# A change to a kernel

A Trainium2 kernel in raw Bass for eight cores. Each change is traced through the code before it is run; then its result is given, and at the end why.

## The inputs

From the reference program:

~~~python
kernel_name = 'mk_decoder_preln_d1_seqx_r4_e43b97'
~~~

The reference program's inputs, by name, type and shape, before any split over the cores:

~~~text
x: float32 [16, 112, 512]
ctx_2048: float32 [16, 375, 512]
mask_BxS2_ik0: int32 [16, 375]
L0_attn_Wq: float32 [512, 512]
L0_attn_Wk: float32 [512, 512]
L0_attn_Wv: float32 [512, 512]
L0_attn_Wo: float32 [512, 512]
L0_attn_Wdown: float32 [32, 32]
L0_attn_Wup: float32 [32, 32]
L0_xattn_Wq: float32 [512, 512]
L0_xattn_bq: float32 [512]
L0_xattn_Wk: float32 [512, 512]
L0_xattn_bk: float32 [512]
L0_xattn_Wv: float32 [512, 512]
L0_xattn_bv: float32 [512]
L0_xattn_Wo: float32 [512, 512]
L0_xattn_bo: float32 [512]
L0_xattn_ln_gamma: float32 [512]
L0_xattn_ln_beta: float32 [512]
L0_xattn_residual_scale: float32 []
L0_ffn_W1: float32 [2048, 512]
L0_ffn_W2: float32 [512, 2048]
L0_ffn_W3: float32 [2048, 512]
~~~

## The kernel

This version passes the check below. Parts that the changes do not touch are left out, as marked.

~~~python
import math
from contextlib import ExitStack
import concourse.bass as bass
from concourse import mybir
F32 = mybir.dt.float32
F32R = mybir.dt.float32r
I32 = mybir.dt.int32
ALU = mybir.AluOpType
ACT = mybir.ActivationFunctionType
AX_X = mybir.AxisListType.X
CORES = 8
B, T, D = 16, 112, 512
NB = B // CORES
S = 375
H, DH = 16, 32
F = 2048
P = 128
KC = D // P
HQ = P // DH
PT = NB * T
QT = HQ * T
KT = 3
KP = S // KT
SE = S + 1
EPS = 1e-5
SCALE = float(DH) ** -0.5
CLIP = 50.0
TOP, BOTTOM = math.exp(CLIP), math.exp(-CLIP)
HC = 256
CHUNKS = F // HC
FT = F // P
HSCALE = float(F) ** -0.5
W2T = 4
PIECES = FT // W2T
UNITS = NB * HQ
TILES = NB * KT
TS = 5
ITEMS = [(j, c) for j, chunks in ((0, range(TS)), (1, range(TS - 1)), (0, range(TS, CHUNKS)), (1, range(TS - 1, CHUNKS))) for c in chunks]
LEVELS = [(width, j, n) for block in range(2) for j in range(NB)
          for width, n in ((2, 2 * block), (2, 2 * block + 1), (4, block)) + ((8, 0),) * block]
QUADS = (0, 2, 1, 3)
SLOT = {"wv": 1, "ctx0": 2, "xk": 3, "ctx1": 4, "wo": 6, "xv": 5, "xo": 0, "f0": 1, "f1": 3, "f2": 6, "f3": 2, "f4": 7, "f5": 4,
        "f6": 5, "f7": 0, "g0": 1, "g1": 3, "g2": 6, "g3": 2}
SPLITS = list(SLOT)
PLAIN = ["wq", "wk", "xq"]
SLOTS = 8
FREE = {"xo": (("q_ready", 2), ("k_ready", 2)), "f0": (("v_ready", 2),), "f1": (("ck_ready", 8),), "f2": (("y1_ready", 2),),
        "f3": (("cv_ready", 3),), "f4": (("cq_ready", 2),), "f5": (("cv_ready", 6),), "f6": (("cv_ready", 6),),
        "f7": (("y2_ready", 2),), "g0": (("rows_ready", TS + 1),), "g1": (("rows_ready", TS + 2),),
        "g2": (("rows_ready", TS + 3),), "g3": (("rows_ready", TS + 4),)}
LATE_SPLITS = {2: (("f5", 0),), 3: (("f5", 1),), 4: (("f6", 0),), 5: (("f6", 1),), 6: (("f7", 0),), 7: (("f7", 1), ("g0", 0)),
               8: (("g0", 1),), 9: (("g1", 0), ("g1", 1)), 10: (("g2", 0), ("g2", 1)), 12: (("g3", 0),), 14: (("g3", 1),)}
ROW_PARTS = ("wo", "xo")
WARM = (15, 1, 3)
def split_count(name, half):
    return 2 * SPLITS.index(name) + half + 1
def level_count(width, j, n):
    return 2 * LEVELS.index((width, j, n)) + 2
def f32(ap):
    return ap.bitcast(F32)
def three_pass(pe, out, w, m, start, stop, **kind):
    pe.matmul(out, w[0], m[0], start=start, stop=False, **kind)
    pe.matmul(out, w[0], m[1], start=False, stop=False, **kind)
    return pe.matmul(out, w[1], m[0], start=False, stop=stop, **kind)
def both(pair, *index):
    return [part[index] for part in pair]
SEMS = ("zeroed padded ones_done consts_done ident_in diag_in had_in small_in wide_in bo_in "
        "stats_done aggr_done veps_done rstd_done xn_done xt_ready x32_done xt_hi_done xt_lo_done "
        "folds_ready folds_done split_hi split_lo "
        "k_ready ks_done q_ready qraw_done qf_ready qs_done v_ready v_done "
        "ck_ready ck_done cv_ready cv_done "
# ... lines 72 to 77 left out
def build(nc, dram):
    with ExitStack() as scope:
        home = {}
        cursor = [nc.sbuf_base]
        def sb(name, shape, dt=F32):
            home[name] = -(-cursor[0] // 32) * 32
            cursor[0] = home[name] + 4 * math.prod(shape[1:])
            return nc.alloc_sbuf_tensor_at(name, shape, dt, offset=home[name])
        def over(name, first, at, shape, dt=F32):
            return nc.alloc_sbuf_tensor_at(name, shape, dt, offset=home[first] + 4 * at)
        def sem(name):
            return scope.enter_context(nc.semaphore(name))
        s = {n: sem(n) for n in SEMS}
        x_in = [sem(f"x_in_{j}") for j in range(NB)]
        arrived = {(n, h): sem(f"in_{n}_{h}") for n in PLAIN + SPLITS for h in range(2)}
        slots = [[sb(f"slot{n}_{part}", [P, KC * D], F32R) for part in ("hi", "lo")] for n in range(SLOTS)]
        raw = [over(f"raw{n}", f"slot{n}_lo", 0, [P, KC * D]) for n in range(SLOTS)]
        plain = {"wq": raw[0], "wk": over("wk_plain", "slot0_hi", 0, [P, KC * D]), "xq": raw[7]}
        x = sb("x", [T, NB, D])
        xn = sb("xn", [T, NB, D])
        xt = [sb(f"xt_{part}", [P, KC, PT], F32R) for part in ("hi", "lo")]
# ... lines 99 to 117 left out
        x32 = stage[:, 6080:6080 + KC * PT].rearrange("p (c n) -> p c n", c=KC)
# ... lines 119 to 130 left out
        hid = [over("hid_hi", "stage", 2 * FT * PT, [P, FT, PT], F32R), over("hid_lo", "stage", FT * PT, [P, FT, PT], F32R)]
# ... lines 132 to 134 left out
        bank = [scope.enter_context(nc.psum_tensor(f"bank{n}", [P, 512], F32)) for n in range(8)]
        def out_bank(j, pair):
            return bank[4 + 2 * j + pair]
# ... lines 138 to 143 left out
        def halves(name, half):
            src = raw[SLOT[name]]
            if name[:3] == "ctx":
                r = slice(2 * half, 2 * half + 2)
                return [a[:, 0:KC * SE].rearrange("p (c s) -> p c s", c=KC)[:, r, 0:S] for a in [src] + slots[SLOT[name]]]
            r = slice(half * KC * D // 2, (half + 1) * KC * D // 2)
            return [a[:, r] for a in [src] + slots[SLOT[name]]]
        block = scope.enter_context(nc.Block())
        @block.sync
        def _(sp):
            def load(name, parts=range(2)):
                for sem_name, value in FREE.get(name, ()):
                    sp.wait_ge(s[sem_name], value)
                for half in parts:
                    if name in ROW_PARTS:
                        src = dram[name].rearrange("(h r) (m n) -> r h m n", h=HQ, m=KC)
                        dst = raw[SLOT[name]][:].rearrange("p (h n) -> p h n", h=HQ)
                        two = slice(2 * half, 2 * half + 2)
                        for mt in range(KC):
                            sp.dma_start(dst[DH * mt:DH * (mt + 1), two], src[:, two, mt]).then_inc(arrived[name, half], 16)
                    elif name[:3] == "ctx":
                        src = dram[name].rearrange("p (c s) -> p c s", c=KC)[:, 2 * half:2 * half + 2]
                        sp.dma_start(halves(name, half)[0], src).then_inc(arrived[name, half], 16)
                    else:
                        n = KC * D // 2
                        dst = (plain[name] if name in PLAIN else raw[SLOT[name]])[:, half * n:(half + 1) * n]
                        sp.dma_start(dst, dram[name][:, half * n:(half + 1) * n]).then_inc(arrived[name, half], 16)
            for j in range(NB):
                sp.dma_start(x[:, j], dram["x"][:, j]).then_inc(x_in[j], 16)
            turns = [(name, half) for name in ("wq", "wk", "wv", "ctx0", "xk") for half in range(2)]
            for n, (name, half) in enumerate(turns):
                if n >= 2:
                    sp.wait_ge(arrived[turns[n - 2]], 16)
                load(name, (half,))
            for dst, name in ((bq[:], "bq"), (bk[:], "bk"), (mask[:], "mask")):
                sp.dma_start(dst, dram[name]).then_inc(s["small_in"], 16)
            sp.dma_start(rs[:], dram["rs"].to_broadcast([P, 1])).then_inc(s["small_in"], 16)
            load("ctx1")
            load("wo")
            load("xv")
            sp.dma_start(bv[:], dram["bv"].to_broadcast([KP, D])).then_inc(s["wide_in"], 16)
            load("xq")
            load("xo")
            sp.dma_start(bo, dram["bo"].to_broadcast([T, D])).then_inc(s["bo_in"], 16)
            sp.dma_start(had[:], dram["had"]).then_inc(s["had_in"], 16)
            sp.dma_start(gamma[:], dram["gamma"].to_broadcast([T, D])).then_inc(s["wide_in"], 16)
            sp.dma_start(beta[:], dram["beta"].to_broadcast([T, D])).then_inc(s["wide_in"], 16)
            for name in SPLITS[SPLITS.index("f0"):]:
                load(name)
            for j in range(NB):
                sp.wait_ge(s["out_ready"], j + 1)
                sp.dma_start(dram["out"][j], x[:, j]).then_inc(s["out_done"], 16)
            sp.wait_ge(s["out_done"], 16 * NB)
        @block.gpsimd
        def _(pool):
            inverted = [0]
            def inverse_deviation(r, j):
                inverted[0] += 1
                pool.wait_ge(s["aggr_done"], NB * r + j + 1)
                pool.tensor_tensor(veps[:, j:j + 1], mv[:, j, 1:2], eps[0:T, j:j + 1], ALU.add).then_inc(s["veps_done"], 1)
                pool.wait_ge(s["veps_done"], inverted[0])
                pool.tensor_tensor(rstd[:, j:j + 1], veps[:, j:j + 1], minus_half[0:T, j:j + 1], ALU.pow).then_inc(s["rstd_done"], 1)
            def normalise(u):
                pool.wait_ge(s["rtotal_done"], u + 1)
                pool.tensor_tensor(e[:, u % 4], e[:, u % 4], rtotal[:, u % 2].unsqueeze(2).to_broadcast([T, KC, T]),
                                   ALU.mult).then_inc(s["norm_done"], 1)
            def delta_scale(j):
                pool.wait_ge(s["yaggr_done"], j + 1)
                pool.tensor_scalar(ysc[:, j, 0:1], ymv[:, j, 1:2], rs2[0:T], EPS, ALU.mult, ALU.add).then_inc(s["ysc_step"], 1)
                pool.wait_ge(s["ysc_step"], 2 * j + 1)
                pool.tensor_tensor(ysc[:, j, 1:2], ysc[:, j, 0:1], minus_half[0:T, 0:1], ALU.pow).then_inc(s["ysc_step"], 1)
            def add_beta(j):
                pool.tensor_tensor(x[:, j], x[:, j], beta[:], ALU.add).then_inc(s["xb_done"], 1)
            pool.memset(ones[:], 1.0).then_inc(s["ones_done"], 1)
            pool.memset(down_bd, 0.0).then_inc(s["zeroed"], 1)
            pool.memset(up_bd, 0.0).then_inc(s["zeroed"], 1)
            pool.memset(eps[:], EPS).then_inc(s["consts_done"], 1)
            pool.memset(minus_half[:], -0.5).then_inc(s["consts_done"], 1)
            for n in range(NB):
                for part in context(n):
                    pool.memset(f32(part[:, :, S:SE]), 0.0).then_inc(s["padded"], 1)
            pool.wait_ge(s["consts_done"], 2)
            for j in range(NB):
                inverse_deviation(0, j)
            for u in range(UNITS):
                normalise(u)
            pool.wait_ge(s["wide_in"], 48)
            pool.wait_ge(s["rs_step"], 2)
            pool.tensor_scalar(gamma[:], gamma[:], rs[0:T], None, ALU.mult).then_inc(s["gamma_done"], 1)
            for j in range(NB):
                inverse_deviation(1, j)
            for j in range(NB):
                pool.wait_ge(s["xn_done"], NB + j + 1)
                add_beta(j)
            for j in range(NB):
                delta_scale(j)
                inverse_deviation(2, j)
        @block.tensor
        def _(pe):
            def split_ready(name, half=None):
                pe.wait_ge(s["split_lo"], split_count(name, 1 if half is None else half))
            def multiply_ones(times):
                for _ in range(times):
                    pe.matmul(bank[4][0:T, 0:T], ones[:], ones[:], start=True, stop=True)
            def transpose_x(r, j, out):
                pe.wait_ge(s["xn_done"], NB * r + j + 1)
                for c in range(KC):
                    last = pe.transpose(out[:, c * T:(c + 1) * T], xn[:, j, c * P:(c + 1) * P], ident[0:T, 0:T])
                last.then_inc(s["xt_ready"], 1)
            def project_plain(name, mts, out, ready):
                w = plain[name][:].rearrange("p (c d) -> p c d", c=KC)
                for c in range(KC):
                    if mts[0] == 0 and c % 2 == 0:
                        pe.wait_ge(arrived[name, c // 2], 16)
                    for o, mt in enumerate(mts):
                        last = pe.matmul(out[o // 2][:, o % 2 * PT:(o % 2 + 1) * PT], w[:, c, mt * P:(mt + 1) * P], x32[:, c],
                                         start=c == 0 and o % 2 == 0, stop=c == KC - 1, skip_group_check=True)
                        if c == KC - 1 and o % 2:
                            last.then_inc(s[ready], 1)
            def cross_query(j, out):
                w = plain["xq"][:].rearrange("p (c d) -> p c d", c=KC)
                for half in range(2):
                    pe.wait_ge(arrived["xq", half], 16)
                for mt in range(KC):
                    for c in range(KC):
                        last = pe.matmul(out[:, mt * T:(mt + 1) * T], w[:, c, mt * P:(mt + 1) * P], x32[:, c, j * T:(j + 1) * T],
                                         start=c == 0, stop=c == KC - 1)
                last.then_inc(s["cq_ready"], 1)
            def rows(name, j, out):
                w = weight(name)
                for c in range(KC):
                    last = three_pass(pe, out, both(xt, slice(None), c, slice(j * T, (j + 1) * T)), both(w, slice(None), c), c == 0, c == KC - 1)
                return last
            def context_keys(n, mt):
                w, ctx, out = weight("xk"), context(n), bank[4 + mt % 2]
                for c in range(KC):
                    last = three_pass(pe, out[:, 0:SE], both(w, slice(None), c, slice(mt * P, (mt + 1) * P)),
                                      both(ctx, slice(None), c), c == 0, c == KC - 1)
                last.then_inc(s["ck_ready"], 1)
            def context_values(n, kt, out):
                w, ctx = weight("xv"), context(n)
                for c in range(KC):
                    last = three_pass(pe, out[0:KP, :], both(ctx, slice(None), c, slice(kt * KP, (kt + 1) * KP)),
                                      both(w, slice(None), c), c == 0, c == KC - 1)
                last.then_inc(s["cv_ready"], 1)
# ... lines 289 to 312 left out
            def fold_outputs(j):
                pe.wait_ge(s["oraw_done"], j + 1)
                pe.matmul(bank[6 + j][:, 0:QT], fold_v[:], oraw[:, j], start=True, stop=True).then_inc(s["of_ready"], 1)
            def self_output(j, out):
                split_ready("wo")
                pe.wait_ge(s["ot_lo_done"], j + 1)
                rows("wo", j, out[0:T, :]).then_inc(s["y1_ready"], 1)
            def cross_scores(n):
                j, kt = n // KT, n % KT
                for mt in range(KC):
                    for h in range(HQ):
                        if mt == 0 and n:
                            pe.wait_ge(s["cexp_done"], HQ * (n - 1) + h + 1)
                        r = slice(DH * h, DH * (h + 1))
                        last = pe.matmul(bank[h][0:KP, mt * T:(mt + 1) * T], k2[r, j, mt, kt * KP:(kt + 1) * KP],
                                         q2[r, mt, j * T:(j + 1) * T], start=True, stop=True)
                        if mt == KC - 1:
                            last.then_inc(s["cs_ready"], 1)
            def cross_attend(n):
                j, kt = n // KT, n % KT
                for h in range(HQ):
                    out = out_bank(j, h // 2)
                    pe.wait_ge(s["clip_done"], HQ * n + h + 1)
                    for sums in range(2):
                        at = (2 * sums + h % 2) * T
                        for mt in range(KC):
                            head = mt * HQ + h
                            w = ones[:, 0:DH] if sums else v2[:, j, kt, head * DH:(head + 1) * DH]
                            last = pe.matmul(out[DH * mt:DH * (mt + 1), at:at + T], w, e2[:, n % 2, h, mt * T:(mt + 1) * T],
                                             start=kt == 0 and at == 0, stop=kt == KT - 1, skip_group_check=True)
                last.then_inc(s["cav_ready"], 1)
# ... lines 344 to 363 left out
            def turn(p):
                pe.wait_ge(s["rhf_done"], p + 1)
                if p >= 2:
                    pe.wait_ge(s["near_step"], 2 * (p - 1))
                for t in range(2):
                    last = pe.transpose(bank[4 + p % 2][:, t * T:(t + 1) * T], rows_h[:, p % 2, t * P:(t + 1) * P], ident[0:T, 0:T])
                last.then_inc(s["turned"], 1)
            def hadamard(p):
                pe.wait_ge(s["ht_done"], p + 1)
                pe.matmul(bank[4 + p % 2][:, PT:2 * PT], had[:], ht[:, p % 2], start=True, stop=True).then_inc(s["hd_ready"], 1)
            def down(j, quad, parts=range(4)):
                pe.wait_ge(s["hid_lo_done"], KC * j + QUADS.index(quad) + 1)
                for f in (4 * quad + part for part in parts):
                    group, t = f // 8, f % 8
                    name = f"g{t // 2}"
                    split_ready(name, group)
                    at = group * 2 * D + t % 2 * D
                    last = three_pass(pe, bank[6 + j][0:T, :], both(hid, slice(None), f, slice(j * T, (j + 1) * T)),
                                      [part[:, at:at + D] for part in slots[SLOT[name]]], f == 0, f == FT - 1)
                if quad == QUADS[-1]:
                    last.then_inc(s["y3_ready"], 1)
            pe.wait_ge(s["ones_done"], 1)
            multiply_ones(WARM[0])
            pe.wait_ge(s["ident_in"], 16)
            for j in range(NB):
                transpose_x(0, j, bank[6 + j])
                multiply_ones(WARM[1 + j])
            pe.wait_ge(s["x32_done"], 2)
            project_plain("wq", (0, 1, 2, 3), (bank[2], bank[3]), "q_ready")
            pe.wait_ge(s["diag_in"], 16 * 2 * HQ)
            pe.matmul(bank[5][:, 0:P], down_bd, down_bd, start=True, stop=True)
            pe.matmul(bank[5][:, P:2 * P], down_bd, up_bd, start=True, stop=True).then_inc(s["folds_ready"], 1)
            project_plain("wk", (0, 1), (bank[0],), "k_ready")
            pe.wait_ge(s["folds_done"], 2)
            for half in range(2):
                pe.wait_ge(s["qraw_done"], half + 1)
                pe.matmul(bank[6 + half][:, 0:2 * PT], fold_q[:], qraw[:, 2 * half:2 * half + 2].rearrange("p c n -> p (c n)"),
                          start=True, stop=True).then_inc(s["qf_ready"], 1)
            project_plain("wk", (2, 3), (bank[1],), "k_ready")
            split_ready("wv")
            pe.wait_ge(s["xt_lo_done"], 2)
            rows("wv", 0, bank[4][0:T, :]).then_inc(s["v_ready"], 1)
            pe.wait_ge(s["ks_done"], 2)
            pe.wait_ge(s["qs_done"], 2)
            scores(range(HQ))
            rows("wv", 1, bank[5][0:T, :]).then_inc(s["v_ready"], 1)
            pe.wait_ge(s["padded"], 2 * NB)
            split_ready("xk")
# ... lines 412 to 415 left out
            for u in range(UNITS):
# ... lines 417 to 424 left out
                else:
                    pe.wait_ge(*((s["ck_done"], 8) if u == 6 else (s["x1_done"], 1)))
                    context_values(0, u - 6, bank[5 - u % 2])
                attend(u)
# ... lines 429 to 437 left out
            context_values(0, 2, bank[5])
            fold_outputs(1)
            pe.wait_ge(s["cv_done"], 2)
            pe.wait_ge(s["x32_done"], 3)
            cross_query(0, bank[4])
            self_output(1, bank[6])
            pe.wait_ge(s["pt_done"], UNITS)
# ... lines 445 to 452 left out
            context_values(1, 1, bank[7])
            cross_scores(2)
            cross_attend(1)
            pe.wait_ge(s["x32_done"], 4)
            cross_query(1, bank[6])
            cross_attend(2)
            pe.wait_ge(s["cv_done"], 5)
# ... lines 460 to 470 left out
            pe.wait_ge(s["cexp_done"], HQ * TILES)
            pe.wait_ge(s["xt_lo_done"], 3)
            pe.wait_ge(s["had_in"], 16)
            for p in range(len(ITEMS)):
                if p == TS - 1:
                    transpose_x(2, 1, out_bank(1, 1))
                if p == TS:
                    pe.wait_ge(s["xt_lo_done"], 4)
                up_rows(p, range(2))
                if p >= 2:
# ... lines 481 to 487 left out
                if p >= 2:
                    hadamard(p - 1)
            last = len(ITEMS) - 1
            down(0, QUADS[0], (0, 1))
            turn(last)
            down(0, QUADS[0], (2, 3))
            hadamard(last)
            for quad in QUADS[1:]:
                down(0, quad)
            for quad in QUADS:
                down(1, quad)
        @block.scalar
        def _(act):
            def split_hi(name, half):
                src, hi, _ = halves(name, half)
                act.wait_ge(arrived[name, half], 16 * KC if name in ROW_PARTS else 16)
                act.activation(hi, src, ACT.Copy).then_inc(s["split_hi"], 1)
            def own_x_hi(j):
                act.wait_ge(s["x32_done"], j + 1)
                act.activation(xt[0][:, :, j * T:(j + 1) * T], x32[:, :, j * T:(j + 1) * T], ACT.Copy).then_inc(s["xt_hi_done"], 1)
            def raw_queries(half):
                act.wait_ge(s["q_ready"], half + 1)
                act.activation(qraw[:, 2 * half:2 * half + 2].rearrange("p c n -> p (c n)"), bank[2 + half][:, 0:2 * PT],
                               ACT.Copy).then_inc(s["qraw_done"], 1)
            def own_keys(half):
                act.wait_ge(s["k_ready"], half + 1)
                act.activation(ks[:, 2 * half:2 * half + 2].rearrange("p c n -> p (c n)"), bank[half][:, 0:2 * PT],
                               ACT.Copy).then_inc(s["ks_done"], 1)
            def own_queries(half):
                act.wait_ge(s["qf_ready"], half + 1)
                act.activation(qs[:, 2 * half:2 * half + 2].rearrange("p c n -> p (c n)"), bank[6 + half][:, 0:2 * PT],
                               ACT.Copy).then_inc(s["qs_done"], 1)
            def own_values(j):
                act.wait_ge(s["v_ready"], j + 1)
                act.activation(v[:, j], bank[4 + j][0:T, :], ACT.Copy).then_inc(s["v_done"], 1)
            def context_keys(i):
                n, mt = i // KC, i % KC
                act.wait_ge(s["ck_ready"], i + 1)
                act.activation(k2[:, n, mt], bank[4 + mt % 2][:, 0:SE], ACT.Identity, bias=bk[:, mt:mt + 1]).then_inc(s["ck_done"], 1)
            def exp(u):
                act.wait_ge(s["sub_done"], u + 1)
                act.activation(e[:, u % 4], e[:, u % 4], ACT.Exp, scale=SCALE).then_inc(s["exp_done"], 1)
# ... lines 530 to 545 left out
            def cross_query(j, src):
                act.wait_ge(s["cq_ready"], j + 1)
                for mt in range(KC):
                    last = act.activation(q2[:, mt, j * T:(j + 1) * T], src[:, mt * T:(mt + 1) * T], ACT.Identity, bias=bq[:, mt:mt + 1])
                last.then_inc(s["q2_done"], 1)
# ... lines 551 to 568 left out
            def rows_gate(p):
                act.wait_ge(s["rows_ready"], p + 1)
                if p >= 2:
                    act.wait_ge(s["rhf_done"], p - 1)
                act.activation(gs[:, p % 2], bank[p % 4][0:T, 0:HC], ACT.Silu).then_inc(s["rsilu_done"], 1)
            def turned(p):
                act.wait_ge(s["turned"], p + 1)
                if p >= 2:
                    act.wait_ge(s["hd_ready"], p - 1)
                act.activation(ht[:, p % 2], bank[4 + p % 2][:, 0:PT], ACT.Copy).then_inc(s["ht_done"], 1)
            def odd(p):
                j, c = ITEMS[p]
                act.wait_ge(s["hd_ready"], p + 1)
                act.activation(fly[1][:, 2 * c + 1, j * T:(j + 1) * T], bank[4 + p % 2][:, PT + T:2 * PT], ACT.Copy).then_inc(s["odd_done"], 1)
            def hidden_hi(j):
                act.wait_ge(s["fly_step"], level_count(8, j, 0))
                for quad in QUADS:
                    part = slice(4 * quad, 4 * quad + 4), slice(j * T, (j + 1) * T)
                    act.activation(hid[0][:, part[0], part[1]], fly[1][:, part[0], part[1]], ACT.Copy).then_inc(s["hid_hi_done"], 1)
            act.dma_start(ident[:], dram["ident"]).then_inc(s["ident_in"], 16)
            act.wait_ge(s["zeroed"], 2)
            for g in range(HQ):
                r = slice(DH * g, DH * g + DH)
                act.dma_start(down_bd[r, r], dram["wdown_t"]).then_inc(s["diag_in"], 16)
                act.dma_start(up_bd[r, r], dram["wup"]).then_inc(s["diag_in"], 16)
            for j in range(NB):
                own_x_hi(j)
            raw_queries(0)
            split_hi("wv", 0)
            raw_queries(1)
            split_hi("wv", 1)
            split_hi("ctx0", 0)
            own_keys(0)
            own_queries(0)
            own_queries(1)
            split_hi("ctx0", 1)
            own_keys(1)
            split_hi("xk", 0)
            split_hi("xk", 1)
            own_values(0)
            exp(0)
            exp(1)
            own_values(1)
            split_hi("ctx1", 0)
            act.wait_ge(s["small_in"], 64)
            context_keys(0)
# ... lines 615 to 667 left out
            for p in range(len(ITEMS)):
# ... lines 669 to 676 left out
                    turned(0)
                if p >= 2:
                    odd(p - 1)
                if p == 13:
                    hidden_hi(0)
                for name, half in LATE_SPLITS.get(p, ()):
                    split_hi(name, half)
# ... lines 684 to 687 left out
        def _(dve):
            def split_lo(name, half):
                src, hi, lo = halves(name, half)
                dve.wait_ge(s["split_hi"], split_count(name, half))
                dve.tensor_tensor(lo, src, f32(hi), ALU.subtract).then_inc(s["split_lo"], 1)
            def statistics(r, j):
                n = NB * r + j
                dve.bn_stats(st[:, j], x[:, j]).then_inc(s["stats_done"], 1)
                dve.wait_ge(s["stats_done"], n + 1)
                dve.memset(fence[:], 0.0)
                dve.bn_aggr(mv[:, j], st[:, j]).then_inc(s["aggr_done"], 1)
            def apply(r, j):
                dve.wait_ge(s["rstd_done"], NB * r + j + 1)
                dve.tensor_scalar(xn[:, j], x[:, j], mv[:, j, 0:1], rstd[:, j:j + 1], ALU.subtract, ALU.mult).then_inc(s["xn_done"], 1)
            def own_x(j):
                dve.wait_ge(s["xt_ready"], j + 1)
                dve.tensor_copy(x32[:, :, j * T:(j + 1) * T], bank[6 + j][:, 0:QT].rearrange("p (c t) -> p c t", c=KC)).then_inc(s["x32_done"], 1)
            def own_x_lo(j):
                dve.wait_ge(s["xt_hi_done"], j + 1)
                dve.tensor_tensor(xt[1][:, :, j * T:(j + 1) * T], x32[:, :, j * T:(j + 1) * T], f32(xt[0][:, :, j * T:(j + 1) * T]),
                                  ALU.subtract).then_inc(s["xt_lo_done"], 1)
            def x_lo(j):
                dve.wait_ge(s["xt_hi_done"], NB + j + 1)
                dve.tensor_tensor(xt[1][:, :, j * T:(j + 1) * T], out_bank(j, 1)[:, 0:QT].rearrange("p (c t) -> p c t", c=KC),
                                  f32(xt[0][:, :, j * T:(j + 1) * T]), ALU.subtract).then_inc(s["xt_lo_done"], 1)
            def context_values(i, src):
                dve.wait_ge(s["cv_ready"], i + 1)
                dve.tensor_tensor(v2[:, i // KT, i % KT], src[0:KP, :], bv[:], ALU.add).then_inc(s["cv_done"], 1)
            def from_maximum(u):
                scores = bank[u % HQ][0:T, 0:QT].rearrange("t (c k) -> t c k", c=KC)
# ... lines 718 to 720 left out
                if u >= 4:
                    dve.wait_ge(s["pt_ready"], u - 3)
                dve.tensor_tensor(e[:, u % 4], scores, mx[:, u % 2].unsqueeze(2).to_broadcast([T, KC, T]), ALU.subtract).then_inc(s["sub_done"], 1)
            def invert_total(u):
                dve.wait_ge(s["exp_done"], u + 1)
# ... lines 726 to 780 left out
            def near(p):
                j, c = ITEMS[p]
                a, b = bank[4 + p % 2][:, PT:PT + T], fly[1][:, 2 * c + 1, j * T:(j + 1) * T]
                dve.wait_ge(s["odd_done"], p + 1)
                dve.tensor_tensor(fly[0][:, 2 * c, j * T:(j + 1) * T], a, b, ALU.add).then_inc(s["near_step"], 1)
                dve.tensor_tensor(fly[0][:, 2 * c + 1, j * T:(j + 1) * T], a, b, ALU.subtract).then_inc(s["near_step"], 1)
            def level(width, j, n):
                before = LEVELS.index((width, j, n))
                f = slice(2 * width * n, 2 * width * (n + 1))
                src, dst = (fly[i][:, f, j * T:(j + 1) * T].rearrange("p (two s) t -> p two s t", two=2) for i in ((0, 1) if width != 4 else (1, 0)))
                if width == 2:
                    dve.wait_ge(s["near_step"], 2 * ITEMS.index((j, 2 * n + 1)) + 2)
                if before:
                    dve.wait_ge(s["fly_step"], 2 * before)
                dve.tensor_tensor(dst[:, 0], src[:, 0], src[:, 1], ALU.add).then_inc(s["fly_step"], 1)
                dve.tensor_tensor(dst[:, 1], src[:, 0], src[:, 1], ALU.subtract).then_inc(s["fly_step"], 1)
            def flies(p):
                near(p)
                j, c = ITEMS[p]
                if c % 2:
                    level(2, j, c // 2)
                if c % 4 == 3:
                    level(4, j, c // 4)
                if c == CHUNKS - 1:
                    level(8, j, 0)
            def hidden_lo(j):
                for i, quad in enumerate(QUADS):
                    part = slice(4 * quad, 4 * quad + 4), slice(j * T, (j + 1) * T)
                    dve.wait_ge(s["hid_hi_done"], KC * j + i + 1)
                    dve.tensor_tensor(hid[1][:, part[0], part[1]], fly[1][:, part[0], part[1]], f32(hid[0][:, part[0], part[1]]),
                                      ALU.subtract).then_inc(s["hid_lo_done"], 1)
            def add_ffn(j):
                dve.wait_ge(s["y3_ready"], j + 1)
                dve.tensor_tensor(x[:, j], bank[6 + j][0:T, :], x[:, j], ALU.add).then_inc(s["out_ready"], 1)
            for j in range(NB):
                dve.wait_ge(x_in[j], 16)
                statistics(0, j)
            for j in range(NB):
                apply(0, j)
            for j in range(NB):
                own_x(j)
            for j in range(NB):
                own_x_lo(j)
            dve.wait_ge(s["folds_ready"], 1)
            dve.tensor_copy(fold_q[:], bank[5][:, 0:P]).then_inc(s["folds_done"], 1)
            dve.tensor_copy(fold_v[:], bank[5][:, P:2 * P]).then_inc(s["folds_done"], 1)
# ... lines 827 to 917 left out
            for p in range(2, len(ITEMS)):
# ... lines 919 to 921 left out
                if p == 2:
                    flies(0)
                    apply(2, 1)
                if p == 14:
                    hidden_lo(0)
                flies(p - 1)
                for name, half in LATE_SPLITS.get(p, ()):
                    split_lo(name, half)
            flies(len(ITEMS) - 1)
            hidden_lo(1)
            for j in range(NB):
                add_ffn(j)
def layouts(i):
    import numpy as np
    def stationary(w):
        return w.T.reshape(KC, P, D).transpose(1, 0, 2).reshape(P, KC * D)
    def column(v):
        return v.reshape(KC, P).T
    def hidden(w):
        return w.T.reshape(KC, P, CHUNKS, HC).transpose(2, 1, 0, 3).reshape(CHUNKS, P, KC * HC)
    h = np.ones((1, 1), np.float32)
    while h.shape[0] < P:
        h = np.block([[h, h], [h, -h]])
    w1, w3 = hidden(i["L0_ffn_W1"]), hidden(i["L0_ffn_W3"])
    w2 = i["L0_ffn_W2"].T.reshape(2, PIECES, W2T // 2, P, D).transpose(1, 3, 0, 2, 4).reshape(PIECES, P, W2T * D)
    shared = {
        "wq": stationary(i["L0_attn_Wq"]), "wk": stationary(i["L0_attn_Wk"]), "wv": stationary(i["L0_attn_Wv"]),
        "wo": stationary(i["L0_attn_Wo"]), "wdown_t": i["L0_attn_Wdown"].T, "wup": i["L0_attn_Wup"],
        "xq": stationary(i["L0_xattn_Wq"]), "xk": stationary(i["L0_xattn_Wk"]), "xv": stationary(i["L0_xattn_Wv"]),
        "xo": stationary(i["L0_xattn_Wo"]), "bq": column(i["L0_xattn_bq"]), "bk": column(i["L0_xattn_bk"]),
        "bv": i["L0_xattn_bv"].reshape(1, D), "bo": i["L0_xattn_bo"].reshape(1, D), "gamma": i["L0_xattn_ln_gamma"].reshape(1, D),
        "beta": i["L0_xattn_ln_beta"].reshape(1, D), "rs": i["L0_xattn_residual_scale"].reshape(1, 1),
        "ident": np.eye(P, dtype=np.float32), "had": h,
    }
    for c in range(CHUNKS):
        shared[f"f{c}"] = np.concatenate([w1[c], w3[c]], axis=1)
    for p in range(PIECES):
        shared[f"g{p}"] = w2[p]
    cores = []
    for core in range(CORES):
        r = slice(core * NB, (core + 1) * NB)
        own = {"x": i["x"][r].transpose(1, 0, 2), "mask": i["mask_BxS2_ik0"][r].reshape(NB, KT, KP).transpose(2, 0, 1).reshape(KP, NB * KT)}
        for n in range(NB):
            own[f"ctx{n}"] = i["ctx_2048"][core * NB + n].T.reshape(KC, P, S).transpose(1, 0, 2).reshape(P, KC * S)
        cores.append({"in_" + n: np.ascontiguousarray(a) for n, a in {**shared, **own}.items()})
    return cores
def kernel(**inputs):
# ... lines 969 to 973 left out
    dram = {n[3:]: nc.dram_tensor(n, a.shape, mybir.dt.from_np(a.dtype), kind="ExternalInput").ap() for n, a in cores[0].items()}
    dram["out"] = nc.dram_tensor("out", (NB, T, D), F32, kind="ExternalOutput").ap()
# ... lines 976 to 979 left out
~~~

## The check

Each version is built for the chip and then run in the instruction-level simulator with its race detector on. The run must end, and the outputs must be finite and agree with the reference within bounds. A version can fail by a data race, a semaphore race, a deadlock, NaN or inf, wrong values, a read of memory that it has not written, or a refusal by the build. The simulator fills memory that was never written with NaN and refuses most reads of bytes that still belong to an earlier tile.

## Change 1, to the kernel above

~~~diff
--- before.py
+++ after.py
@@ -39,17 +39,16 @@
 LEVELS = [(width, j, n) for block in range(2) for j in range(NB)
           for width, n in ((2, 2 * block), (2, 2 * block + 1), (4, block)) + ((8, 0),) * block]
 QUADS = (0, 2, 1, 3)
-SLOT = {"wv": 1, "ctx0": 2, "xk": 3, "ctx1": 4, "wo": 6, "xv": 5, "xo": 0, "f0": 1, "f1": 3, "f2": 6, "f3": 2, "f4": 7, "f5": 4,
+SLOT = {"wk": 7, "wv": 1, "ctx0": 2, "xk": 3, "ctx1": 4, "wo": 6, "xv": 5, "xo": 0, "f0": 1, "f1": 3, "f2": 6, "f3": 2, "f4": 7, "f5": 4,
         "f6": 5, "f7": 0, "g0": 1, "g1": 3, "g2": 6, "g3": 2}
 SPLITS = list(SLOT)
-PLAIN = ["wq", "wk", "xq"]
 SLOTS = 8
-FREE = {"xo": (("q_ready", 2), ("k_ready", 2)), "f0": (("v_ready", 2),), "f1": (("ck_ready", 8),), "f2": (("y1_ready", 2),),
+FREE = {"xq": (("k_ready", 2),), "xo": (("q_ready", 2),), "f0": (("v_ready", 2),), "f1": (("ck_ready", 8),), "f2": (("y1_ready", 2),),
         "f3": (("cv_ready", 3),), "f4": (("cq_ready", 2),), "f5": (("cv_ready", 6),), "f6": (("cv_ready", 6),),
         "f7": (("y2_ready", 2),), "g0": (("rows_ready", TS + 1),), "g1": (("rows_ready", TS + 2),),
         "g2": (("rows_ready", TS + 3),), "g3": (("rows_ready", TS + 4),)}
 LATE_SPLITS = {2: (("f5", 0),), 3: (("f5", 1),), 4: (("f6", 0),), 5: (("f6", 1),), 6: (("f7", 0),), 7: (("f7", 1), ("g0", 0)),
-               8: (("g0", 1),), 9: (("g1", 0), ("g1", 1)), 10: (("g2", 0), ("g2", 1)), 12: (("g3", 0),), 14: (("g3", 1),)}
+               8: (("g0", 1),), 9: (("g1", 0), ("g1", 1)), 10: (("g2", 0),), 11: (("g2", 1),), 12: (("g3", 0),), 14: (("g3", 1),)}
 ROW_PARTS = ("wo", "xo")
 WARM = (15, 1, 3)
 def split_count(name, half):
@@ -65,7 +64,7 @@
 def both(pair, *index):
     return [part[index] for part in pair]
 SEMS = ("zeroed padded ones_done consts_done ident_in diag_in had_in small_in wide_in bo_in "
-        "stats_done aggr_done veps_done rstd_done xn_done xt_ready x32_done xt_hi_done xt_lo_done "
+        "stats_done aggr_done veps_done rstd_done xn_done xt_ready x32_done wq_hi wq_lo xt_hi_done xt_lo_done "
         "folds_ready folds_done split_hi split_lo "
         "k_ready ks_done q_ready qraw_done qf_ready qs_done v_ready v_done "
         "ck_ready ck_done cv_ready cv_done "
@@ -89,10 +88,11 @@
             return scope.enter_context(nc.semaphore(name))
         s = {n: sem(n) for n in SEMS}
         x_in = [sem(f"x_in_{j}") for j in range(NB)]
-        arrived = {(n, h): sem(f"in_{n}_{h}") for n in PLAIN + SPLITS for h in range(2)}
+        arrived = {(n, h): sem(f"in_{n}_{h}") for n in SPLITS + ["xq"] for h in range(2)}
+        wq_in = [sem(f"in_wq_{c}") for c in range(KC)]
         slots = [[sb(f"slot{n}_{part}", [P, KC * D], F32R) for part in ("hi", "lo")] for n in range(SLOTS)]
         raw = [over(f"raw{n}", f"slot{n}_lo", 0, [P, KC * D]) for n in range(SLOTS)]
-        plain = {"wq": raw[0], "wk": over("wk_plain", "slot0_hi", 0, [P, KC * D]), "xq": raw[7]}
+        xq = raw[7][:].rearrange("p (c d) -> p c d", c=KC)
         x = sb("x", [T, NB, D])
         xn = sb("xn", [T, NB, D])
         xt = [sb(f"xt_{part}", [P, KC, PT], F32R) for part in ("hi", "lo")]
@@ -166,14 +166,17 @@
                         sp.dma_start(halves(name, half)[0], src).then_inc(arrived[name, half], 16)
                     else:
                         n = KC * D // 2
-                        dst = (plain[name] if name in PLAIN else raw[SLOT[name]])[:, half * n:(half + 1) * n]
+                        dst = raw[7 if name == "xq" else SLOT[name]][:, half * n:(half + 1) * n]
                         sp.dma_start(dst, dram[name][:, half * n:(half + 1) * n]).then_inc(arrived[name, half], 16)
             for j in range(NB):
                 sp.dma_start(x[:, j], dram["x"][:, j]).then_inc(x_in[j], 16)
-            turns = [(name, half) for name in ("wq", "wk", "wv", "ctx0", "xk") for half in range(2)]
+            for c in range(KC):
+                if c:
+                    sp.wait_ge(x_in[0] if c == 1 else x_in[1] if c == 2 else wq_in[0], 16)
+                sp.dma_start(raw[0][:, c * D:(c + 1) * D], dram["wq"][:, c * D:(c + 1) * D]).then_inc(wq_in[c], 16)
+            turns = [(name, half) for name in ("wk", "wv", "ctx0", "xk") for half in range(2)]
             for n, (name, half) in enumerate(turns):
-                if n >= 2:
-                    sp.wait_ge(arrived[turns[n - 2]], 16)
+                sp.wait_ge(wq_in[n + 1] if n < 3 else arrived[turns[n - 3]], 16)
                 load(name, (half,))
             for dst, name in ((bq[:], "bq"), (bk[:], "bk"), (mask[:], "mask")):
                 sp.dma_start(dst, dram[name]).then_inc(s["small_in"], 16)
@@ -190,10 +193,10 @@
             sp.dma_start(beta[:], dram["beta"].to_broadcast([T, D])).then_inc(s["wide_in"], 16)
             for name in SPLITS[SPLITS.index("f0"):]:
                 load(name)
-            for j in range(NB):
-                sp.wait_ge(s["out_ready"], j + 1)
-                sp.dma_start(dram["out"][j], x[:, j]).then_inc(s["out_done"], 16)
-            sp.wait_ge(s["out_done"], 16 * NB)
+            for n, (j, d) in enumerate(((0, slice(0, D)), (1, slice(0, HC)), (1, slice(HC, D)))):
+                sp.wait_ge(s["out_ready"], n + 1)
+                sp.dma_start(dram["out"][j][:, d], x[:, j, d]).then_inc(s["out_done"], 16)
+            sp.wait_ge(s["out_done"], 16 * 3)
         @block.gpsimd
         def _(pool):
             inverted = [0]
@@ -250,23 +253,30 @@
                 for c in range(KC):
                     last = pe.transpose(out[:, c * T:(c + 1) * T], xn[:, j, c * P:(c + 1) * P], ident[0:T, 0:T])
                 last.then_inc(s["xt_ready"], 1)
-            def project_plain(name, mts, out, ready):
-                w = plain[name][:].rearrange("p (c d) -> p c d", c=KC)
+            def project(name, mts, out, ready):
+                w = [part[:].rearrange("p (c d) -> p c d", c=KC) for part in slots[0 if name == "wq" else SLOT[name]]]
                 for c in range(KC):
-                    if mts[0] == 0 and c % 2 == 0:
-                        pe.wait_ge(arrived[name, c // 2], 16)
-                    for o, mt in enumerate(mts):
-                        last = pe.matmul(out[o // 2][:, o % 2 * PT:(o % 2 + 1) * PT], w[:, c, mt * P:(mt + 1) * P], x32[:, c],
-                                         start=c == 0 and o % 2 == 0, stop=c == KC - 1, skip_group_check=True)
-                        if c == KC - 1 and o % 2:
-                            last.then_inc(s[ready], 1)
+                    if name == "wq":
+                        pe.wait_ge(s["wq_lo"], c + 1)
+                    elif mts[0] == 0 and c % 2 == 0:
+                        split_ready(name, c // 2)
+                    for low in range(2):
+                        if name == "wq" and c == 0:
+                            pe.wait_ge(s["xt_lo_done" if low else "xt_hi_done"], NB)
+                        for o, mt in enumerate(mts):
+                            at, m = out[o // 2][:, o % 2 * PT:(o % 2 + 1) * PT], slice(mt * P, (mt + 1) * P)
+                            first, done = c == 0 and low == 0 and o % 2 == 0, c == KC - 1 and low == 1
+                            last = pe.matmul(at, w[0][:, c, m], xt[low][:, c], start=first, stop=done, skip_group_check=True)
+                            if not low:
+                                pe.matmul(at, w[1][:, c, m], xt[0][:, c], start=False, stop=False, skip_group_check=True)
+                            if done and o % 2:
+                                last.then_inc(s[ready], 1)
             def cross_query(j, out):
-                w = plain["xq"][:].rearrange("p (c d) -> p c d", c=KC)
                 for half in range(2):
                     pe.wait_ge(arrived["xq", half], 16)
                 for mt in range(KC):
                     for c in range(KC):
-                        last = pe.matmul(out[:, mt * T:(mt + 1) * T], w[:, c, mt * P:(mt + 1) * P], x32[:, c, j * T:(j + 1) * T],
+                        last = pe.matmul(out[:, mt * T:(mt + 1) * T], xq[:, c, mt * P:(mt + 1) * P], x32[:, c, j * T:(j + 1) * T],
                                          start=c == 0, stop=c == KC - 1)
                 last.then_inc(s["cq_ready"], 1)
             def rows(name, j, out):
@@ -371,15 +381,16 @@
             def hadamard(p):
                 pe.wait_ge(s["ht_done"], p + 1)
                 pe.matmul(bank[4 + p % 2][:, PT:2 * PT], had[:], ht[:, p % 2], start=True, stop=True).then_inc(s["hd_ready"], 1)
-            def down(j, quad, parts=range(4)):
+            def down(j, quad, parts=range(4), d=slice(0, D)):
                 pe.wait_ge(s["hid_lo_done"], KC * j + QUADS.index(quad) + 1)
                 for f in (4 * quad + part for part in parts):
                     group, t = f // 8, f % 8
                     name = f"g{t // 2}"
                     split_ready(name, group)
                     at = group * 2 * D + t % 2 * D
-                    last = three_pass(pe, bank[6 + j][0:T, :], both(hid, slice(None), f, slice(j * T, (j + 1) * T)),
-                                      [part[:, at:at + D] for part in slots[SLOT[name]]], f == 0, f == FT - 1)
+                    last = three_pass(pe, bank[6 + j][0:T, d], both(hid, slice(None), f, slice(j * T, (j + 1) * T)),
+                                      [part[:, at + d.start:at + d.stop] for part in slots[SLOT[name]]], f == 0, f == FT - 1,
+                                      skip_group_check=True)
                 if quad == QUADS[-1]:
                     last.then_inc(s["y3_ready"], 1)
             pe.wait_ge(s["ones_done"], 1)
@@ -388,20 +399,18 @@
             for j in range(NB):
                 transpose_x(0, j, bank[6 + j])
                 multiply_ones(WARM[1 + j])
-            pe.wait_ge(s["x32_done"], 2)
-            project_plain("wq", (0, 1, 2, 3), (bank[2], bank[3]), "q_ready")
+            project("wq", (0, 1, 2, 3), (bank[2], bank[3]), "q_ready")
             pe.wait_ge(s["diag_in"], 16 * 2 * HQ)
             pe.matmul(bank[5][:, 0:P], down_bd, down_bd, start=True, stop=True)
             pe.matmul(bank[5][:, P:2 * P], down_bd, up_bd, start=True, stop=True).then_inc(s["folds_ready"], 1)
-            project_plain("wk", (0, 1), (bank[0],), "k_ready")
+            project("wk", (0, 1), (bank[0],), "k_ready")
             pe.wait_ge(s["folds_done"], 2)
             for half in range(2):
                 pe.wait_ge(s["qraw_done"], half + 1)
                 pe.matmul(bank[6 + half][:, 0:2 * PT], fold_q[:], qraw[:, 2 * half:2 * half + 2].rearrange("p c n -> p (c n)"),
                           start=True, stop=True).then_inc(s["qf_ready"], 1)
-            project_plain("wk", (2, 3), (bank[1],), "k_ready")
+            project("wk", (2, 3), (bank[1],), "k_ready")
             split_ready("wv")
-            pe.wait_ge(s["xt_lo_done"], 2)
             rows("wv", 0, bank[4][0:T, :]).then_inc(s["v_ready"], 1)
             pe.wait_ge(s["ks_done"], 2)
             pe.wait_ge(s["qs_done"], 2)
@@ -438,7 +447,7 @@
             context_values(0, 2, bank[5])
             fold_outputs(1)
             pe.wait_ge(s["cv_done"], 2)
-            pe.wait_ge(s["x32_done"], 3)
+            pe.wait_ge(s["x32_done"], 1)
             cross_query(0, bank[4])
             self_output(1, bank[6])
             pe.wait_ge(s["pt_done"], UNITS)
@@ -453,7 +462,7 @@
             context_values(1, 1, bank[7])
             cross_scores(2)
             cross_attend(1)
-            pe.wait_ge(s["x32_done"], 4)
+            pe.wait_ge(s["x32_done"], 2)
             cross_query(1, bank[6])
             cross_attend(2)
             pe.wait_ge(s["cv_done"], 5)
@@ -494,8 +503,10 @@
             hadamard(last)
             for quad in QUADS[1:]:
                 down(0, quad)
-            for quad in QUADS:
+            for quad in QUADS[:-1]:
                 down(1, quad)
+            for half in range(2):
+                down(1, QUADS[-1], d=slice(half * HC, (half + 1) * HC))
         @block.scalar
         def _(act):
             def split_hi(name, half):
@@ -503,8 +514,12 @@
                 act.wait_ge(arrived[name, half], 16 * KC if name in ROW_PARTS else 16)
                 act.activation(hi, src, ACT.Copy).then_inc(s["split_hi"], 1)
             def own_x_hi(j):
-                act.wait_ge(s["x32_done"], j + 1)
-                act.activation(xt[0][:, :, j * T:(j + 1) * T], x32[:, :, j * T:(j + 1) * T], ACT.Copy).then_inc(s["xt_hi_done"], 1)
+                act.wait_ge(s["xt_ready"], j + 1)
+                act.activation(xt[0][:, :, j * T:(j + 1) * T], bank[6 + j][:, 0:QT].rearrange("p (c t) -> p c t", c=KC),
+                               ACT.Copy).then_inc(s["xt_hi_done"], 1)
+            def query_weight_hi(c):
+                act.wait_ge(wq_in[c], 16)
+                act.activation(slots[0][0][:, c * D:(c + 1) * D], raw[0][:, c * D:(c + 1) * D], ACT.Copy).then_inc(s["wq_hi"], 1)
             def raw_queries(half):
                 act.wait_ge(s["q_ready"], half + 1)
                 act.activation(qraw[:, 2 * half:2 * half + 2].rearrange("p c n -> p (c n)"), bank[2 + half][:, 0:2 * PT],
@@ -591,24 +606,30 @@
                 r = slice(DH * g, DH * g + DH)
                 act.dma_start(down_bd[r, r], dram["wdown_t"]).then_inc(s["diag_in"], 16)
                 act.dma_start(up_bd[r, r], dram["wup"]).then_inc(s["diag_in"], 16)
-            for j in range(NB):
-                own_x_hi(j)
+            query_weight_hi(0)
+            own_x_hi(0)
+            own_x_hi(1)
+            query_weight_hi(1)
+            query_weight_hi(2)
+            query_weight_hi(3)
+            split_hi("wk", 0)
+            split_hi("wk", 1)
             raw_queries(0)
+            raw_queries(1)
             split_hi("wv", 0)
-            raw_queries(1)
-            split_hi("wv", 1)
-            split_hi("ctx0", 0)
             own_keys(0)
             own_queries(0)
             own_queries(1)
+            split_hi("wv", 1)
+            own_keys(1)
+            split_hi("ctx0", 0)
             split_hi("ctx0", 1)
-            own_keys(1)
+            own_values(0)
             split_hi("xk", 0)
             split_hi("xk", 1)
-            own_values(0)
+            own_values(1)
             exp(0)
             exp(1)
-            own_values(1)
             split_hi("ctx1", 0)
             act.wait_ge(s["small_in"], 64)
             context_keys(0)
@@ -677,7 +698,7 @@
                     turned(0)
                 if p >= 2:
                     odd(p - 1)
-                if p == 13:
+                if p == 14:
                     hidden_hi(0)
                 for name, half in LATE_SPLITS.get(p, ()):
                     split_hi(name, half)
@@ -699,13 +720,14 @@
             def apply(r, j):
                 dve.wait_ge(s["rstd_done"], NB * r + j + 1)
                 dve.tensor_scalar(xn[:, j], x[:, j], mv[:, j, 0:1], rstd[:, j:j + 1], ALU.subtract, ALU.mult).then_inc(s["xn_done"], 1)
-            def own_x(j):
-                dve.wait_ge(s["xt_ready"], j + 1)
-                dve.tensor_copy(x32[:, :, j * T:(j + 1) * T], bank[6 + j][:, 0:QT].rearrange("p (c t) -> p c t", c=KC)).then_inc(s["x32_done"], 1)
             def own_x_lo(j):
                 dve.wait_ge(s["xt_hi_done"], j + 1)
-                dve.tensor_tensor(xt[1][:, :, j * T:(j + 1) * T], x32[:, :, j * T:(j + 1) * T], f32(xt[0][:, :, j * T:(j + 1) * T]),
-                                  ALU.subtract).then_inc(s["xt_lo_done"], 1)
+                dve.tensor_tensor(xt[1][:, :, j * T:(j + 1) * T], bank[6 + j][:, 0:QT].rearrange("p (c t) -> p c t", c=KC),
+                                  f32(xt[0][:, :, j * T:(j + 1) * T]), ALU.subtract).then_inc(s["xt_lo_done"], 1)
+            def query_weight_lo(c):
+                dve.wait_ge(s["wq_hi"], c + 1)
+                dve.tensor_tensor(slots[0][1][:, c * D:(c + 1) * D], raw[0][:, c * D:(c + 1) * D], f32(slots[0][0][:, c * D:(c + 1) * D]),
+                                  ALU.subtract).then_inc(s["wq_lo"], 1)
             def x_lo(j):
                 dve.wait_ge(s["xt_hi_done"], NB + j + 1)
                 dve.tensor_tensor(xt[1][:, :, j * T:(j + 1) * T], out_bank(j, 1)[:, 0:QT].rearrange("p (c t) -> p c t", c=KC),
@@ -801,26 +823,29 @@
                     level(2, j, c // 2)
                 if c % 4 == 3:
                     level(4, j, c // 4)
-                if c == CHUNKS - 1:
-                    level(8, j, 0)
-            def hidden_lo(j):
-                for i, quad in enumerate(QUADS):
+            def hidden_lo(j, parts=range(4)):
+                for i in parts:
+                    quad = QUADS[i]
                     part = slice(4 * quad, 4 * quad + 4), slice(j * T, (j + 1) * T)
                     dve.wait_ge(s["hid_hi_done"], KC * j + i + 1)
                     dve.tensor_tensor(hid[1][:, part[0], part[1]], fly[1][:, part[0], part[1]], f32(hid[0][:, part[0], part[1]]),
                                       ALU.subtract).then_inc(s["hid_lo_done"], 1)
-            def add_ffn(j):
-                dve.wait_ge(s["y3_ready"], j + 1)
-                dve.tensor_tensor(x[:, j], bank[6 + j][0:T, :], x[:, j], ALU.add).then_inc(s["out_ready"], 1)
+            def add_ffn(j, count, d):
+                dve.wait_ge(s["y3_ready"], count)
+                dve.tensor_tensor(x[:, j, d], bank[6 + j][0:T, d], x[:, j, d], ALU.add).then_inc(s["out_ready"], 1)
             for j in range(NB):
                 dve.wait_ge(x_in[j], 16)
                 statistics(0, j)
             for j in range(NB):
                 apply(0, j)
-            for j in range(NB):
-                own_x(j)
-            for j in range(NB):
-                own_x_lo(j)
+            query_weight_lo(0)
+            own_x_lo(0)
+            own_x_lo(1)
+            query_weight_lo(1)
+            query_weight_lo(2)
+            query_weight_lo(3)
+            split_lo("wk", 0)
+            split_lo("wk", 1)
             dve.wait_ge(s["folds_ready"], 1)
             dve.tensor_copy(fold_q[:], bank[5][:, 0:P]).then_inc(s["folds_done"], 1)
             dve.tensor_copy(fold_v[:], bank[5][:, P:2 * P]).then_inc(s["folds_done"], 1)
@@ -922,15 +947,20 @@
                 if p == 2:
                     flies(0)
                     apply(2, 1)
+                flies(p - 1)
+                if p == 13:
+                    level(8, 0, 0)
                 if p == 14:
-                    hidden_lo(0)
-                flies(p - 1)
+                    hidden_lo(0, range(2))
                 for name, half in LATE_SPLITS.get(p, ()):
                     split_lo(name, half)
+            hidden_lo(0, range(2, 4))
             flies(len(ITEMS) - 1)
+            level(8, 1, 0)
             hidden_lo(1)
-            for j in range(NB):
-                add_ffn(j)
+            add_ffn(0, 1, slice(0, D))
+            for half in range(2):
+                add_ffn(1, half + 2, slice(half * HC, (half + 1) * HC))
 def layouts(i):
     import numpy as np
     def stationary(w):
~~~

### Trace

1. The diff, hunk by hunk.
- `SLOT` gains `"wk": 7`, first in `SPLITS`; `PLAIN` goes; `FREE` gates `xq` on `k_ready` 2 and `xo` on `q_ready` 2; `g2` half 1 moves to p=11.
- New semaphores `wq_hi`, `wq_lo` and four `wq_in`; `in_wq_0/1` go from `arrived`; `xq` is a view of `raw[7]`.
- `wq` loads in four pieces into `raw[0]`; the `turns` waits change.
- Output goes in three DMAs, `out_ready` 1 to 3, `out_done` 48.
- `project` becomes three F32R passes over `slots` and `xt`; the `x32_done` waits fall by 2 and an `xt_lo_done` wait goes.
- `down` takes a column slice `d`; the last quad of j=1 runs in two halves of `bank[7]`.
- ACT: `own_x_hi` reads `bank[6+j]`, `query_weight_hi` is added, the early order changes, `hidden_hi(0)` moves to p=14.
- DVE: `own_x` goes, `own_x_lo` reads PSUM, `query_weight_lo` is added, `level(8)` moves, `hidden_lo(0)` is split, `add_ffn` takes column halves.

2. Do split counts match issue order? `split_count("wk",0)` = 1, `("wk",1)` = 2, `("wv",0)` = 3, `("wv",1)` = 4, ctx0 5 and 6, xk 7 and 8. ACT issues wk0, wk1, wv0, wv1, ctx0 0/1, xk 0/1, ctx1 in that order. DVE issues the wk pair before the unseen part. `LATE_SPLITS` 10 then 11 keeps g2 half 0 before half 1. Counts agree.

3. Loading. `wq` piece 1 waits `x_in[0]`, piece 2 `x_in[1]`, piece 3 `wq_in[0]`. Turns n=0, 1, 2 wait `wq_in[1]`, `[2]`, `[3]`; n=3 waits `arrived["wk",0]`; n=7 (xk half 1) waits `arrived` of `turns[4]`, ctx0 half 0. Each is one DMA of 16, so a wait for 16 means all its data landed. Every wait names an earlier DMA, so no cycle arises here.

4. Who fills the `wq` operands? `query_weight_hi(c)` waits `wq_in[c]` and writes `slots[0][0]` columns `c*D:(c+1)*D`. `query_weight_lo(c)` waits `wq_hi` c+1 and rewrites `raw[0]` in place as `slots[0][1]`, the same address. PE waits `wq_lo` c+1 before reading either part. At c=0 it also waits `xt_hi_done` 2, then `xt_lo_done` 2 before the low pass. All operands are written before their first read.

5. Accumulation in `project`. For wq, c=0, low=0, o=0 starts bank 2 and clears its written bits; the `w[1]` matmul adds. o=1 has no start, so its clear columns are overwritten; its `w[1]` matmul adds. o=2 starts bank 3 likewise. At c=3, low=1, o=1 and o=3 each give one `q_ready`, total 2. wk gives one `k_ready` per call. The Trainium skill's PSUM page states that matmuls without the first flag overwrite clear bits and add on set ones, so the sums are right.

6. Can `xq` or `xo` land over live weights? `xq` overwrites `slot7_lo` after `k_ready` 2, which follows the last wk matmul. `xo` overwrites `slot0_lo` after `q_ready` 2, the last wq matmul; its high split follows its arrival. `k_ready` needs nothing SP issues after the `xq` wait. Both are ordered.

7. Bank 6 and 7 at the start. ACT `own_x_hi(0)` reads bank 6 after `xt_ready` 1; DVE `own_x_lo(0)` waits `xt_hi_done` 1. While DVE reads bank 6, ACT may read bank 7: different banks. PE rewrites banks 6 and 7 for `fold_q` only after `xt_lo_done` 2. Clean.

8. Does the ACT order close a cycle? `raw_queries` needs wq; `own_keys(0)` needs `k_ready` 1, hence wk splits already issued; `own_queries` needs `folds_done` 2, which DVE gives after the wk splits. `own_keys(1)` needs the second wk call, after the query folds. `own_values(0)` needs wv splits, already issued on ACT; the DVE part sits in left-out lines. `own_values(1)` needs `ks_done` 2 and `qs_done` 2, both issued earlier. No cycle appears in printed lines.

9. `x32_done`. The two `own_x` increments go and the waits drop 3 to 1 and 4 to 2. The remaining writer is in left-out lines, so its own wait cannot be checked. The removed `xt_lo_done` wait before `rows("wv", 0, ...)` is covered by the one inside `project("wq", ...)`, earlier in the PE stream.

10. Butterfly order. `ITEMS` places j=0, c=7 at p=11 and j=1, c=4 at p=12. At loop p=12, `flies(11)` runs `level(4,0,1)`; at p=13, `flies(12)` has even c, then `level(8,0,0)` follows, matching `LEVELS`. At p=14, `flies(13)` starts `level(2,1,2)`. The last is `flies(15)`, then `level(8,1,0)`. ACT's `hidden_hi(0)` at p=14 needs only DVE's p=13 work, whose `odd(12)` ACT issued at p=13. `hidden_lo(0, range(2,4))` precedes `flies(15)`; PE's first `down(0, 0)` needs only `hid_lo_done` 1. No stall.

11. The tail. PE runs `for half in range(2): down(1, QUADS[-1], d=...)`. Each call has quad 3, f = 12 to 15, three matmuls each, into `bank[7][0:112, d]`. `down(0, 3)` makes `y3_ready` 1; half 0 makes it 2; half 1 makes it 3. Start was given only at f=0, so the sums stay correct.

12. What holds half 1 against the reader of half 0? DVE `add_ffn(1, 2, slice(0, HC))` does `dve.wait_ge(s["y3_ready"], count)` with count 2, then reads `bank[6 + j][0:T, d]`, that is bank 7, columns 0 to 255. PE, after the increment to 2, goes straight to half 1. Its only waits are `hid_lo_done` (KC + 4 = 8, already met for half 0) and `split_ready` of g2 and g3, group 1, also already met. It then writes bank 7, columns 256 to 511, with 12 matmuls. No wait on `out_ready` or any DVE semaphore stands between.

13. Is disjointness by column enough? The Trainium skill's PSUM page says a TensorE write and a VectorE read of one bank and quadrant at once collide, disjoint columns included, and asks for ordering by bank rather than address. Partitions 0 to 111 are shared by both. Twelve 256-column F32R matmuls outlast the start of a 256-column DVE read, so overlap is expected. In the old tail the single `y3_ready` per j came after all writes to that bank, so this pairing is new.

14. Could another line order it? `add_ffn(0, 1, ...)` reads bank 6 and may delay DVE if it starts late, but PE is already well into j=1 by then; bank 6 closed long before. After `hidden_lo(1)`, DVE has only the three `add_ffn` calls, so it is idle at `y3_ready` 2. Nothing separates the two accesses.

15. Remaining: the output DMAs wait `out_ready` 1, 2, 3 and read exactly the columns added, with `out_done` 48 matching three. Semaphores grow by four, and no SBUF is added. Operand forms are legal: `own_x_lo` takes one PSUM input and one SBUF input.

16. Weighing. The projection rewrite, slot move and level order hold on the printed lines. The fault met is at the end: VectorE reads bank 7 for the first half while TensorE writes the second half in it, unordered. The forecast is a PSUM bank conflict, counted as a data race; the doubt is whether the detector objects to disjoint columns.

Verdict before the run: it fails with a data race (chance of passing: 30 in 100).

### Result

The version failed with a data race.

~~~text
PsumBankConflict: PSUM bank conflict (core 0): DVE READ(bank7) and the earlier PE WRITE(bank7) both use PSUM bank 7, partitions 0-31, and nothing orders them: the earlier instruction is PE instruction #1151 and engine DVE is only synchronized with PE instructions through #1139.
Prior Instruction I-1719 :  PE Matmult out=[dt.float32@bank7_set+256:[[512, 112], [1, 256]]] in=[dt.float32r@slot2_hi_53_set+1792:[[2048, 128], [1, 256]], dt.float32r@hid_lo_108_set+3472:[[3584, 128], [1, 112]]] start_tensor_calc=False stop_tensor_calc=True tile_size=(128, 128) tile_position=(0, 0)  update:S[y3_ready]++1
Current Instruction I-2633 : DVE TensorTensor wait:S[y3_ready]>=2 out=[dt.float32@x_73_set+512:[[1024, 112], [1, 256]]] in=[dt.float32@bank7_set:[[512, 112], [1, 256]], dt.float32@x_73_set+512:[[1024, 112], [1, 256]]] op=AluOpType.add  update:S[out_ready]++1
~~~

## Trying a fix

Steps 12 and 13 found this: PE #1139 raises `y3_ready` to 2, and #1151, the twelfth half-1 matmul, writes `bank7` at +256 beside DVE I-2633. A second bank separates the halves and keeps their overlap, which a wait on `out_ready` would lose.

~~~diff
--- before.py
+++ after.py
@@ -389,5 +389,5 @@
                     split_ready(name, group)
                     at = group * 2 * D + t % 2 * D
-                    last = three_pass(pe, bank[6 + j][0:T, d], both(hid, slice(None), f, slice(j * T, (j + 1) * T)),
+                    last = three_pass(pe, bank[4 if d.start else 6 + j][0:T, d], both(hid, slice(None), f, slice(j * T, (j + 1) * T)),
                                       [part[:, at + d.start:at + d.stop] for part in slots[SLOT[name]]], f == 0, f == FT - 1,
                                       skip_group_check=True)
@@ -504,8 +504,7 @@
             for quad in QUADS[1:]:
                 down(0, quad)
-            for quad in QUADS[:-1]:
-                down(1, quad)
             for half in range(2):
-                down(1, QUADS[-1], d=slice(half * HC, (half + 1) * HC))
+                for quad in QUADS:
+                    down(1, quad, d=slice(half * HC, (half + 1) * HC))
         @block.scalar
         def _(act):
@@ -833,5 +832,5 @@
             def add_ffn(j, count, d):
                 dve.wait_ge(s["y3_ready"], count)
-                dve.tensor_tensor(x[:, j, d], bank[6 + j][0:T, d], x[:, j, d], ALU.add).then_inc(s["out_ready"], 1)
+                dve.tensor_tensor(x[:, j, d], bank[4 if d.start else 6 + j][0:T, d], x[:, j, d], ALU.add).then_inc(s["out_ready"], 1)
             for j in range(NB):
                 dve.wait_ge(x_in[j], 16)
~~~

Half 0 sums all 16 tiles in bank 7 and half 1 in bank 4, each with its own start at f=0, so DVE reads bank 7 while PE writes bank 4. `y3_ready` still ends at 3. The new risk is bank 4's last readers, `turned(14)`, `odd(14)` and `near(14)`: `hid_lo_done` 5 follows them through `near_step` and `fly_step`. Only left-out uses of bank 4 remain a doubt. Chance of passing: 90 in 100.

The patched version passed the check.

The run confirms that giving half 1 its own bank removes the conflict and leaves the results within bounds; the patched version was not run on a chip. The patch cures the fault and keeps DVE's add of half 0 free to overlap PE's half 1. It gives up whole-width matmuls for the first three quads of j=1, so PE issues 36 more. Making PE wait for `out_ready` 2 before half 1 was another place to mend.

## Why change 1 failed

The deciding rule is in the message and on the Trainium skill's PSUM page: two engines must be ordered per bank and 32-partition quadrant, disjoint columns included. Before the change, one count per j came after the last write to that j's bank, so no TensorE write remained for the add to meet.

A chip would be harmed whenever the two overlap: that page measures this engine pairing as an error with wrong data. This kernel on a chip: not run.

The trace in hindsight. The forecast was right. Steps 12 and 13 decided it, and the result settles step 16's doubt: the checker objects although the columns are disjoint. Step 10 is false in one phrase: "PE's first `down(0, 0)` needs only `hid_lo_done` 1". It also waits for `split_ready("g0", 0)`, `split_lo` 33, issued at p=7, so the conclusion stands. Step 12's "No wait on `out_ready` or any DVE semaphore" is too wide: DVE raises both `hid_lo_done` and `split_lo`, on which half 1 waits, but it gives those counts before the read, so they do not hold half 1 behind it. Steps 13 and 14 guess at timing ("overlap is expected", "idle at `y3_ready` 2"); the missing order suffices. Step 9 rests on left-out lines; the patched version, which keeps those waits, passed.

To carry over. When a change splits a PSUM result into pieces so that another engine can read the first piece early, check that the later pieces go into another bank or another 32-partition quadrant, or that their writes wait for that read, since disjoint columns do not keep a TensorE write and a VectorE read apart.
